# A change to a kernel

A Trainium2 kernel in Tile for eight cores. Each change is traced through the code before it is run; then its result is given, and at the end why.

## The inputs

From the reference program:

~~~python
kernel_name = 'mk_macaron_d1_jaxref_r4_59a0f5'
~~~

The reference program's inputs, by name, type and shape, before any split over the cores:

~~~text
L0_attn_x: bfloat16 [8, 1024, 256]
L0_attn_W: bfloat16 [256, 256]
L0_attn_k_norm_w: bfloat16 [16]
L0_attn_o_norm_w: bfloat16 [256]
L0_attn_o_norm_b: bfloat16 [256]
L0_attn_eta_raw: bfloat16 [16]
L0_attn_lam_logit: bfloat16 [16]
L0_ffn_wf: bfloat16 [256, 256]
L0_ffn_uf: bfloat16 [256, 256]
L0_ffn_bf: bfloat16 [256]
L0_ffn_wi: bfloat16 [256, 256]
L0_ffn_ui: bfloat16 [256, 256]
L0_ffn_bi: bfloat16 [256]
L0_ffn_wc: bfloat16 [256, 256]
L0_ffn_uc: bfloat16 [256, 256]
L0_ffn_bc: bfloat16 [256]
L0_ffn_wo: bfloat16 [256, 256]
L0_ffn_uo: bfloat16 [256, 256]
L0_ffn_bo: bfloat16 [256]
L0_ffn_in_c: bfloat16 [256]
~~~

## The kernel

This version passes the check below.

~~~python
import numpy as np
import ml_dtypes
import concourse.bass as bass
import concourse.tile as tile
from concourse import mybir
from concourse.libnrt import PhysicalAddress, get_dma_mask_from_physical, logical_to_physical_core_id
BF = mybir.dt.bfloat16
F32 = mybir.dt.float32
I32 = mybir.dt.int32
ALU = mybir.AluOpType
ACTF = mybir.ActivationFunctionType
GROUPS = [list(range(8))]
EPS_RMS = float(np.finfo(np.float32).eps)
def input_shard_spec():
    return {"L0_attn_x": (None, ("core_a", "core_b", "hbm"), None)}
def _consts():
    p = np.arange(128)
    bf, f, s, o = {}, {}, {}, {}
    bf["ident"] = np.eye(128)
    bf["neg"] = -np.eye(128)
    bf["m8"] = p[:, None] // 16 == np.arange(8)[None, :]
    bf["i32"] = p[:, None] % 32 == np.arange(32)[None, :]
    bf["s0"] = p[:, None] % 32 - 16 == np.arange(16)[None, :]
    bf["aug"] = (p[:, None] == np.arange(128)[None, :]) & (p[:, None] % 32 >= 16)
    f["m8"] = p[:, None] // 16 == np.arange(8)[None, :]
    f["m4"] = p[:, None] // 32 == np.arange(4)[None, :]
    f["h4"] = (p[:, None] // 16) % 4 == np.arange(4)[None, :]
    h = np.arange(16)
    s["ohbh"] = p[None, :] % 16 == h[:, None]
    s["oh4"] = p[None, :] // 32 == h[:, None] % 4
    s["hq"] = h[:, None] // 4 == np.arange(4)[None, :]
    s["id16"] = np.eye(16)
    s["ones"] = np.ones((16, 128))
    m = np.arange(33)
    j = p % 32
    to = np.zeros((33, 16, 128))
    for i in range(16):
        to[:, i, :] = (32 - m[:, None] == 16 + i - j[None, :]) & (j[None, :] < 16)
    o["to"] = to.reshape(33, 2048)
    o["e1"] = 32 - m[:, None] == j[None, :] + 1
    o["e2"] = 32 - m[:, None] == 31 - j[None, :]
    return bf, f, s, o
def _pack(d, dt):
    offs, arrs, o = {}, [], 0
    for k, v in d.items():
        offs[k] = (o, v.shape[1])
        arrs.append(v.astype(np.float32))
        o += v.shape[1]
    return np.ascontiguousarray(np.concatenate(arrs, 1).astype(dt)), offs
class K:
    pass
def kernel(tc, ins, outs):
    with tc.sbuf_pool(name="pers", bufs=1) as pp:
        _body(tc, tc.nc, pp, ins, outs)
def _body(tc, nc, pp, ins, outs):
    V, S, P, G = nc.vector, nc.scalar, nc.tensor, nc.gpsimd
    mm = nc.tensor.matmul
    packs = [_pack(d, t) for d, t in zip(_consts(), (ml_dtypes.bfloat16, np.float32, np.float32, ml_dtypes.bfloat16))]
    drams = [nc.inline_tensor(a, name=f"cst{i}") for i, (a, _) in enumerate(packs)]
    bg_aug = nc.inline_tensor(np.ascontiguousarray(np.tile(_consts()[0]["aug"], (1, 48)).astype(ml_dtypes.bfloat16)), name="bg_aug")
    bg_zero = nc.inline_tensor(np.zeros((1, 8192), ml_dtypes.bfloat16), name="bg_zero")
    ctile = [pp.tile(list(packs[i][0].shape), (BF, F32, F32)[i], name=f"cst{i}") for i in range(3)]
    def C(i, k):
        o, n = packs[i][1][k]
        return ctile[i][:, o:o + n]
    def copy(eng, out, in_, scale=None):
        if eng is S:
            S.activation(out, in_, ACTF.Copy, **({} if scale is None else {"scale": scale}))
        elif scale is None:
            eng.tensor_copy(out, in_)
        else:
            eng.tensor_scalar(out, in_, scale, None, op0=ALU.mult)
    late = []
    ylast, op_ = [], [None]
    def after(a, b, sync=False):
        tc.add_manual_dep(a.ins, b.ins.name, mybir.DependencyInfo(mybir.DependencyClass.Sync if sync else mybir.DependencyClass.NoSync, mybir.DependencyReason.DATA), reason="order")
    alt = [0]
    def evac(out, in_):
        alt[0] ^= 1
        copy(S if alt[0] else V, out, in_)
    x0 = pp.tile([128, 8, 256], BF, name="x0")
    X1 = pp.tile([128, 8, 256], BF, name="X1")
    x1b = pp.tile([128, 8, 256], BF, name="x1b")
    wT = {k: pp.tile([128, 2, 256], BF, name=f"T_{k}") for k in
          ("wi", "wc", "wf", "ui", "uc", "uf", "wo", "uo", "W")}
    nat = {}
    ident = C(0, "ident")
    tb = K()
    c0 = pp.tile([128, 2], BF, name="c0")
    TU = pp.tile([128, 16, 16], BF, name="TU")
    TO = pp.tile([128, 16, 16], BF, name="TO")
    W1 = pp.tile([128, 16, 16], BF, name="W1")
    W2 = pp.tile([128, 16, 16], BF, name="W2")
    LAM = pp.tile([128, 4, 4, 16], BF, name="LAM")
    onw = pp.tile([128, 256], BF, name="onw")
    onb = pp.tile([128, 256], BF, name="onb")
    rhs16 = pp.tile([128, 16], BF, name="rhs16")
    mw4 = pp.tile([128, 4], F32, name="mw4")
    bbc = pp.tile([128, 16], F32, name="bbc")
    epsr = pp.tile([128, 1], F32, name="epsr")
    nhalf = pp.tile([128, 8], F32, name="nhalf")
    dummy = pp.tile([128, 1], F32, name="dummy")
    OTbs = [pp.tile([128, 8, 16, 64], BF, name=f"OTb{h}") for h in range(2)]
    Ktms = [pp.tile([128, 4, 64, 16], BF, name=f"Ktm{h}") for h in range(2)]
    Mbs = [pp.tile([128, 48, 4, 32], BF, name=f"Mb{h}") for h in range(2)]
    Eb = pp.tile([128, 28, 4, 32], BF, name="Eb")
    Sall = pp.tile([128, 8, 64], BF, name="Sall")
    aug = C(0, "aug").rearrange("p (a y) -> p a y", a=4)[:, :, 16:32]
    xr_ = ins["L0_attn_x"][:, :, :].rearrange("b p d -> p b d")
    IN = {"W": "L0_attn_W"}
    def src(k):
        return ins[IN.get(k, "L0_ffn_" + k)]
    def rstd(pool, mv, eps, name, pw=True):
        n = mv.shape[1]
        if pw:
            r = pool.tile([128, 2, n], F32, name=f"r_{name}")
            G.tensor_scalar(r[:, 0], mv[:, :, 1], eps, None, op0=ALU.add)
            G.tensor_tensor(r[:, 1], r[:, 0], nhalf[:, 0:n], op=ALU.pow)
            return r[:, 1]
        t = pool.tile([128, 6, n], F32, name=f"rt_{name}")
        v, y, a, h, p, r = (t[:, k] for k in range(6))
        V.tensor_scalar(v, mv[:, :, 1], eps, None, op0=ALU.add)
        V.tensor_scalar(y.bitcast(I32), v.bitcast(I32), -0.5, float(0x5F3759DF), op0=ALU.mult, op1=ALU.add)
        for k in range(2):
            dst = h if k == 0 else r
            src_ = y if k == 0 else h
            V.tensor_tensor(a, src_, src_, op=ALU.mult)
            V.tensor_tensor(a, a, v, op=ALU.mult)
            V.tensor_scalar(a, a, -0.5, 1.5, op0=ALU.mult, op1=ALU.add)
            V.tensor_tensor(dst, a, src_, op=ALU.mult)
        return r
    def stats(pool, srcs, name):
        n = len(srcs)
        st = pool.tile([128, n, 6], F32, name=f"st_{name}")
        mv = pool.tile([128, n, 2], F32, name=f"mv_{name}")
        for k, a in enumerate(srcs):
            V.bn_stats(st[:, k, :], a)
            V.bn_aggr(mv[:, k, :], st[:, k, :])
        return mv
    natp = tc.sbuf_pool(name="nat", bufs=1)
    np_ = natp.__enter__()
    oh = np_.tile(list(packs[3][0].shape), BF, name="oh")
    def OH(k):
        o, n = packs[3][1][k]
        return oh[:, o:o + n]
    def loadw(k, eng):
        nat[k] = np_.tile([128, 2, 256], BF, name=f"n_{k}")
        eng.dma_start(out=nat[k][:], in_=src(k)[:, :].rearrange("(mc p) i -> p mc i", p=128))
    warm = np_.tile([128, 512], BF, name="warm")
    V.memset(warm[:], 0.0)
    hd = np_.tile([16, 3], BF, name="hd")
    cin = np_.tile([128, 2], BF, name="cin")
    nc.sync.dma_start(out=x0[:, 0:2, :], in_=xr_[:, 0:2, :])
    S.dma_start(out=ctile[0][:], in_=drams[0][:, :])
    for k in ("wi", "ui", "wc", "uc"):
        loadw(k, nc.sync)
    for k in ("wf", "uf"):
        loadw(k, nc.sync)
    nc.sync.dma_start(out=x0[:, 2:8, :], in_=xr_[:, 2:8, :])
    for k in ("wo", "uo", "W"):
        loadw(k, nc.sync)
    V.memset(nhalf[:], -0.5)
    V.memset(epsr[:], EPS_RMS)
    for w, bnm in (("wi", "bi"), ("wc", "bc"), ("wf", "bf"), ("wo", "bo")):
        G.dma_start(out=wT[w][127:128, 1, :], in_=ins["L0_ffn_" + bnm][:].unsqueeze(0))
    with nc.allow_non_contiguous_dma(reason="tiny"):
        G.dma_start(out=cin[:], in_=ins["L0_ffn_in_c"][:].rearrange("(m p) -> p m", p=128))
        for k, nm in enumerate(("L0_attn_lam_logit", "L0_attn_eta_raw", "L0_attn_k_norm_w")):
            G.dma_start(out=hd[:, k:k + 1], in_=ins[nm][:].unsqueeze(1))
    G.dma_start(out=ctile[2][:], in_=drams[2][:, :])
    G.dma_start(out=oh[:], in_=drams[3][:, :])
    G.dma_start(out=ctile[1][:], in_=drams[1][:, :])
    G.dma_start(out=onw[:], in_=ins["L0_attn_o_norm_w"][:].partition_broadcast(128))
    last_in = G.dma_start(out=onb[:], in_=ins["L0_attn_o_norm_b"][:].partition_broadcast(128))
    def backgrounds():
        for c in range(8):
            G.memset(OTbs[0][:, c:c + 1].rearrange("p a b c -> p (a b c)").bitcast(F32), 0.0)
        for h in range(2):
            for c in range(4):
                G.memset(Ktms[h][:, c].rearrange("p b c -> p (b c)").bitcast(F32), 0.0)
        G.tensor_scalar(onw[:], onw[:], 2.0, None, op0=ALU.mult)
        G.tensor_scalar(onb[:], onb[:], 2.0, None, op0=ALU.mult)
        G.tensor_copy(Sall[:, 0, :].rearrange("p (g e) -> p g e", g=4), C(0, "s0").unsqueeze(1).to_broadcast([128, 4, 16]))
    for h in range(2):
        after(nc.sync.dma_start(out=Mbs[h][:].rearrange("p n a y -> p (n a y)"), in_=bg_aug[:, :]), last_in, True)
    nc.sync.dma_start(out=Eb[:].rearrange("p n a y -> p (n a y)"), in_=bg_aug[:, 0:28 * 128])
    nc.sync.dma_start(out=OTbs[1][:].rearrange("p a b c -> p (a b c)"), in_=bg_zero[:, :].flatten().partition_broadcast(128))
    def transpose_w(psp, k, eng, fold):
        ps = psp.tile([128, 512], F32, name="tp", tag="ps")
        for kc in range(2):
            for mc in range(2):
                o = ps[:, kc * 256 + mc * 128:kc * 256 + mc * 128 + 128]
                first = kc == 0 and mc == 0
                last = kc == 1 and mc == 1
                if fold:
                    mm(o, nat[k][:, mc, 255:256].to_broadcast([128, 128]), C(0, "neg"), start=first, stop=False)
                mm(o, nat[k][:, mc, kc * 128:kc * 128 + 128], ident, start=first and not fold, stop=last)
        if fold:
            copy(eng, wT[k][:, 0, :], ps[:, 0:256])
            copy(eng, wT[k][0:127, 1, :], ps[0:127, 256:512])
        else:
            copy(eng, wT[k][:].rearrange("p a b -> p (a b)"), ps[:])
    tbl = {}
    def tables_a(psp):
        t = np_.tile([16, 8], F32, name="hv")
        lam, oml, b = t[:, 0:1], t[:, 1:2], t[:, 3:4]
        S.activation(lam, hd[:, 0:1], ACTF.Sigmoid)
        S.activation(oml, hd[:, 0:1], ACTF.Sigmoid, scale=-1.0)
        S.activation(t[:, 2:3], hd[:, 1:2], ACTF.Tanh)
        G.tensor_tensor(b, oml, t[:, 2:3], op=ALU.mult)
        G.tensor_scalar(b, b, 1.0 / 16.0, None, op0=ALU.mult)
        G.tensor_tensor(t[:, 4:5], hd[:, 2:3], hd[:, 2:3], op=ALU.mult)
        Pd = np_.tile([16, 33], F32, name="Pd")
        sq = np_.tile([16, 6], F32, name="sq")
        G.memset(Pd[:, 32:33], 1.0)
        G.tensor_copy(Pd[:, 31:32], lam)
        G.tensor_copy(sq[:, 0:1], lam)
        for k in range(1, 6):
            G.tensor_tensor(sq[:, k:k + 1], sq[:, k - 1:k], sq[:, k - 1:k], op=ALU.mult)
            n = 1 << k
            w = min(n, 33 - n)
            G.tensor_scalar(Pd[:, 33 - n - w:33 - n], Pd[:, 33 - w:33], sq[:, k:k + 1], None, op0=ALU.mult)
        rh = np_.tile([16, 96], F32, name="rh")
        G.tensor_copy(rh[:, 0:16], C(2, "id16"))
        G.tensor_scalar(rh[:, 16:32], C(2, "id16"), b, None, op0=ALU.mult)
        G.tensor_scalar(rh[:, 32:48], C(2, "id16"), t[:, 4:5], None, op0=ALU.mult)
        G.tensor_scalar(rh[:, 48:63], Pd[:, 17:32], b, None, op0=ALU.mult)
        G.tensor_scalar(rh[:, 64:68], C(2, "hq"), Pd[:, 0:1], None, op0=ALU.mult)
        G.tensor_copy(rh[:, 63:64], t[:, 4:5])
        Vp = np_.tile([128, 31], BF, name="Vp")
        G.memset(Vp[:], 0.0)
        G.tensor_scalar(rhs16[:, 0:8], C(0, "m8"), 1.0 / 16.0, None, op0=ALU.mult)
        tbl.update(t=t, Pd=Pd, rh=rh, Vp=Vp)
    def tables_b(psp):
        t, Pd, rh, Vp = (tbl[k] for k in ("t", "Pd", "rh", "Vp"))
        ps = psp.tile([128, 512], F32, name="tp", tag="ps")
        mm(ps[0:33, 0:32], Pd[:], rh[:, 0:32], start=True, stop=True)
        mm(ps[:, 32:64], C(2, "ones"), rh[:, 16:48], start=True, stop=True)
        mm(ps[:, 64:80], C(2, "ohbh"), rh[:, 48:64], start=True, stop=True)
        mm(ps[:, 80:84], C(2, "oh4"), rh[:, 64:68], start=True, stop=True)
        PT = np_.tile([33, 32], BF, name="PT")
        hb = np_.tile([128, 52], F32, name="hb")
        V.tensor_copy(PT[:], ps[0:33, 0:32])
        V.tensor_copy(hb[:], ps[:, 32:84])
        w2row, vv, w2col, l32 = hb[:, 16:32], hb[:, 32:47], hb[:, 47:48], hb[:, 48:52]
        G.tensor_copy(bbc[:], hb[:, 0:16])
        ps2 = psp.tile([128, 512], F32, name="tp", tag="ps")
        for i in range(16):
            mm(ps2[:, i * 16:i * 16 + 16], OH("to")[:, i * 128:i * 128 + 128], PT[:, 16:32], start=True, stop=True)
        mm(ps2[:, 256:272], OH("e1"), PT[:, 0:16], start=True, stop=True)
        mm(ps2[:, 272:288], OH("e2"), PT[:, 16:32], start=True, stop=True)
        V.tensor_copy(TO[:], ps2[:, 0:256].rearrange("p (i h) -> p i h", i=16))
        e12 = np_.tile([128, 2, 16], F32, name="e12")
        V.tensor_copy(e12[:], ps2[:, 256:288].rearrange("p (a h) -> p a h", a=2))
        G.tensor_copy(Vp[:, 0:15], vv)
        for i in range(16):
            V.tensor_copy(TU[:, i, :], Vp[:, 15 - i:31 - i])
        G.tensor_copy(W1[:], e12[:, 0, :].unsqueeze(2).to_broadcast([128, 16, 16]))
        G.tensor_tensor(W2[:], e12[:, 1, :].unsqueeze(2).to_broadcast([128, 16, 16]),
                        w2row.unsqueeze(1).to_broadcast([128, 16, 16]), op=ALU.mult)
        for hq in range(4):
            G.tensor_scalar(LAM[:, hq], C(0, "i32")[:, 0:16].unsqueeze(1).to_broadcast([128, 4, 16]), l32[:, hq:hq + 1], None, op0=ALU.mult)
        G.tensor_scalar(rhs16[:, 8:16], C(0, "m8"), w2col, None, op0=ALU.mult)
        G.tensor_scalar(mw4[:], C(1, "h4"), w2col, None, op0=ALU.mult)
    XG = (("wi", "ui", 0), ("wf", "uf", 1), ("wc", "uc", 2))
    def ffn(ph, stages, early, hooks, finish):
        with tc.sbuf_pool(name=f"f{ph}", bufs=1) as sp, tc.sbuf_pool(name=f"g{ph}", bufs=2) as wk, \
                tc.psum_pool(name=f"pg{ph}", bufs=1) as pg, tc.psum_pool(name=f"ph{ph}", bufs=4) as php:
            xn = sp.tile([128, 8, 256], BF, name="xn")
            xT = sp.tile([128, 8, 2, 128], BF, name="xT")
            cfin = sp.tile([128, 2, 128], BF, name="cfin")
            V.memset(xn[:, :, 255:256], 1.0)
            def tr(b):
                ps = php.tile([128, 512], F32, name="tr", tag="ps")
                for kc in range(2):
                    mm(ps[:, kc * 128:kc * 128 + 128], xn[:, b, kc * 128:kc * 128 + 128], ident, start=True, stop=True)
                copy(S, xT[:, b].rearrange("p k q -> p (k q)"), ps[:, 0:256])
            def warmup(n, t, dep=None):
                wps = pg.tile([128, 512], F32, name="warm", tag="pc1")
                for k in range(n):
                    op = mm(wps[:], t[:, 0:128], t, start=True, stop=True)
                    if dep is not None:
                        after(op, dep)
            if ph == 1:
                warmup(6, warm[:])
            st = stages(xn, sp, php)
            next(st)
            if ph == 2:
                warmup(22, wT["W"][:].rearrange("p a b -> p (a b)"), ylast[0])
            if early is not None:
                early(php)
            next(st)
            tr(0)
            gc = []
            for s in range(2):
                g = wk.tile([128, 256], BF, name="gc", tag=f"gc{s}")
                V.tensor_copy(g[:, 128:256].rearrange("p (a b) -> p a b", a=2), c0[:].unsqueeze(2).to_broadcast([128, 2, 64]))
                gc.append(g)
            tr(1)
            next(st)
            hp = []
            def hpart(q):
                ps = php.tile([128, 512], F32, name="h", tag="ps")
                for e in range(2):
                    for kc in range(2):
                        mm(ps[:, e * 256:e * 256 + 256], xT[:, 2 * q + e, kc, :], wT["wo"][:, kc, :],
                           start=(e == 0 and kc == 0), stop=False)
                hp.append(ps)
            for t in range(8):
                for s in range(2):
                    pf = pg.tile([128, 256], F32, name="pf", tag=f"pf{s}")
                    pc = pg.tile([128, 128], F32, name="pc", tag=f"pc{s}")
                    def part(which, r):
                        for w, u, g in (XG[2], XG[0], XG[1]):
                            for mc in range(2):
                                o = pc[:, mc * 64:mc * 64 + 64] if g == 2 else pf[:, g * 128 + mc * 64:g * 128 + mc * 64 + 64]
                                for kc in range(2):
                                    st = which == 0 and g != 1 and mc == 0 and kc == 0
                                    en = which == 1 and g != 0 and mc == 1 and kc == 1
                                    mm(o, wT[(w, u)[which]][:, kc, mc * 128:mc * 128 + 128], r(kc), start=st, stop=en)
                    part(0, lambda kc: xT[:, t, kc, s * 64:s * 64 + 64])
                    part(1, lambda kc: gc[s][:, 128 + kc * 64:192 + kc * 64])
                    sg = wk.tile([128, 256], BF, name="sg", tag=f"sg{s}")
                    S.activation(gc[s][:, 0:128], pc[:], ACTF.Tanh)
                    S.activation(sg[:], pf[:], ACTF.Sigmoid)
                    pr = wk.tile([128, 256], BF, name="pr", tag=f"pr{s}")
                    V.tensor_tensor(pr[:], sg[:], gc[s][:], op=ALU.mult)
                    if t < 7:
                        g = wk.tile([128, 256], BF, name="gc", tag=f"gc{s}")
                        V.tensor_tensor(g[:, 128:256], pr[:, 0:128], pr[:, 128:256], op=ALU.add)
                        gc[s] = g
                    else:
                        V.tensor_tensor(cfin[:, :, s * 64:s * 64 + 64], pr[:, 0:128].rearrange("p (a b) -> p a b", a=2),
                                        pr[:, 128:256].rearrange("p (a b) -> p a b", a=2), op=ALU.add)
                if t + 2 < 8:
                    tr(t + 2)
                if t == 0:
                    for _ in st:
                        pass
                if t in hooks:
                    hooks[t](php)
                if t >= 6:
                    hpart(2 * t - 12)
                    hpart(2 * t - 11)
            for q in range(4):
                for kc in range(2):
                    mm(hp[q][:], cfin[:, kc, :], wT["uo"][:, kc, :].unsqueeze(1).to_broadcast([128, 2, 256]),
                       start=False, stop=(kc == 1))
                hh = wk.tile([128, 512], BF, name="hh", tag="hh")
                S.activation(hh[:], hp[q][:], ACTF.Tanh)
                finish(q, hh)
    def stages1(xn, sp, php):
        def prep(bs):
            n = f"l{bs[0]}"
            mv = stats(sp, [x0[:, b, :] for b in bs], n)
            r = rstd(sp, mv, 1e-5, n, bs[0] > 2)
            for k, b in enumerate(bs):
                V.tensor_scalar(xn[:, b, 0:255], x0[:, b, 0:255], mv[:, k, 0:1], r[:, k:k + 1], op0=ALU.subtract, op1=ALU.mult)
        prep([0, 1])
        yield
        yield
        prep([2, 3])
        yield
        prep([4, 5, 6, 7])
    def early(psp):
        for n, (k, fold) in enumerate((("wi", 1), ("ui", 0), ("wc", 1), ("uc", 0), ("wf", 1), ("uf", 0))):
            transpose_w(psp, k, V if k in ("ui", "uc") else S, fold)
        V.tensor_copy(c0[:], cin[:])
    def hook_x1b(psp):
        V.tensor_scalar(x1b[:], x0[:], 2.0, None, op0=ALU.mult)
    def hook(*fs):
        return lambda p: [f(p) for f in fs]
    hooks1 = {0: hook(tables_a, lambda p: backgrounds()), 1: lambda p: transpose_w(p, "wo", S, 1), 2: lambda p: transpose_w(p, "uo", S, 0),
              3: lambda p: transpose_w(p, "W", S, 0), 4: tables_b, 5: hook_x1b}
    def fin1(q, hh):
        o = slice(2 * q, 2 * q + 2)
        V.tensor_tensor(X1[:, o, :].rearrange("p a b -> p (a b)"), hh[:], x1b[:, o, :].rearrange("p a b -> p (a b)"), op=ALU.add)
    ffn(1, stages1, early, hooks1, fin1)
    S.activation(dummy[:], X1[:, 7, 0:1], ACTF.Sqrt, bias=epsr[:], scale=0.0)
    natp.__exit__(None, None, None)
    tailp = tc.sbuf_pool(name="tail", bufs=1)
    tl = tailp.__enter__()
    HT = tl.tile([128, 32, 128], BF, name="HT")
    pay = tl.tile([128, 8, 64], BF, name="pay")
    Er = tl.tile([128, 8, 64], BF, name="Er")
    Sin = tl.tile([128, 8, 64], BF, name="Sin")
    def masked(out, in_, m, eng=None):
        copy(eng or V, out, in_, m)
    def half(hb, sp, wk, ps_):
        bs = slice(4 * hb, 4 * hb + 4)
        n = f"{hb}"
        def T_(shape, name, tag=None, dt=BF):
            return sp.tile(shape, dt, name=name + n, tag=(tag or name) + n)
        def bank(name):
            return ps_.tile([128, 512], F32, name=name + n, tag="ps")
        OTb, Ktm, Mb = OTbs[hb], Ktms[hb], Mbs[hb]
        mv = stats(sp, [X1[:, 4 * hb + k, :] for k in range(4)], "a" + n)
        r = rstd(sp, mv, 4e-5, "a" + n)
        xn = T_([128, 4, 256], "axn")
        for k in range(4):
            V.tensor_scalar(xn[:, k, :], X1[:, 4 * hb + k, :], mv[:, k, 0:1], r[:, k:k + 1], op0=ALU.subtract, op1=ALU.mult)
        yield
        xT = T_([128, 4, 2, 128], "axT")
        sq = T_([128, 4, 2, 128], "asq", tag="asq")
        xps = []
        for k2 in range(2):
            ps = bank("xt")
            for k in range(2):
                for kc in range(2):
                    mm(ps[:, (k * 2 + kc) * 128:(k * 2 + kc) * 128 + 128], xn[:, 2 * k2 + k, kc * 128:kc * 128 + 128], ident, start=True, stop=True)
            S.activation(sq[:, 2 * k2:2 * k2 + 2].rearrange("p a b c -> p (a b c)"), ps[:], ACTF.Square)
            xps.append(ps)
        pss = bank("ss")
        for k in range(8):
            mm(pss[:, k * 16:k * 16 + 16], sq[:, k // 2, k % 2, :], rhs16[:], start=True, stop=True)
        sv = pss[:, 0:128].rearrange("p (k a h) -> p k a h", k=8, a=2)
        sk = T_([128, 8, 8], "sk", dt=F32)
        rk = T_([128, 64], "rk", dt=F32)
        S.activation(sk[:], sv[:, :, 0, :], ACTF.Sqrt, bias=epsr[:])
        if hb == 1:
            S.activation(dummy[:], sk[:, 0, 0:1], ACTF.Sigmoid)
        V.reciprocal(rk[:], sk[:].rearrange("p a b -> p (a b)"))
        kk = T_([128, 8, 8], "kk", dt=F32)
        S.activation(kk[:], sv[:, :, 1, :], ACTF.Copy)
        for k2 in range(2):
            copy(S, xT[:, 2 * k2:2 * k2 + 2].rearrange("p a b c -> p (a b c)"), xps[k2][:])
        kp = T_([128, 64, 16], "kp")
        kpf = kp[:].rearrange("p (b h) d -> p b (h d)", b=4)
        KT = T_([128, 8, 128], "KT")
        Db = T_([128, 64, 8, 16], "Db")
        KTm = Db[:].rearrange("p a b c -> p (a b c)")[:, 0:4096].rearrange("p (a k q) -> p a k q", a=4, k=8)
        for k2 in range(2):
            pr = slice(32 * k2, 32 * k2 + 32)
            V.tensor_tensor(kp[:, pr], xn[:, 2 * k2:2 * k2 + 2].rearrange("p b (h d) -> p (b h) d", d=16),
                            rk[:, pr].unsqueeze(2).to_broadcast([128, 32, 16]), op=ALU.mult)
            ps = bank("kt")
            for k in range(2):
                for kc in range(2):
                    mm(ps[:, (k * 2 + kc) * 128:(k * 2 + kc) * 128 + 128], kpf[:, 2 * k2 + k, kc * 128:kc * 128 + 128], ident, start=True, stop=True)
            copy(S, KT[:, 4 * k2:4 * k2 + 4].rearrange("p a b -> p (a b)"), ps[:])
        yield
        for a in range(4):
            masked(KTm[:, a], KT[:], mw4[:, a:a + 1], (V, V, S, V)[a])
        NG = T_([128, 32, 64], "NG")
        for g in range(2):
            gp = [bank("gr") for _ in range(2)]
            for a in range(4):
                for c in range(4):
                    for q in range(2):
                        s = slice(64 * q, 64 * q + 64)
                        mm(gp[q][32 * c:32 * c + 32, a * 128:a * 128 + 128], KT[s, 4 * g + a, 32 * c:32 * c + 32],
                           KTm[s, :, 4 * g + a, 32 * c:32 * c + 32], start=True, stop=True)
            for q in range(2):
                out = NG[:].rearrange("k i (g a q e) -> k g q a e i", g=2, a=4, q=2)[:, g, q]
                copy((S, V)[q], out, gp[q][:].rearrange("k (a e i) -> k a e i", a=4, e=4))
        yield
        T = T_([128, 16, 16, 4], "T", tag="KT")
        idv = ident.rearrange("k (a c h j) -> k a h c j", a=2, c=2, h=2)
        for ig in range(2):
            ps = bank("un")
            pv = ps[:].rearrange("p (i u j) -> p i u j", i=8, u=4)
            for k in range(8):
                for hf in range(2):
                    for c2 in range(2):
                        mm(pv[64 * c2:64 * c2 + 64, k, 2 * hf:2 * hf + 2], NG[:, 16 * hf + ig * 8 + k, :], idv[:, c2, hf], start=True, stop=True)
            V.tensor_tensor(T[:, ig * 8:ig * 8 + 8].rearrange("p i j u -> p i u j"), pv,
                            TU[:, ig * 8:ig * 8 + 8].unsqueeze(2).to_broadcast([128, 8, 4, 16]), op=ALU.mult)
        V.memset(T[:].rearrange("p i j u -> p (i j) u")[:, 0:256:17, :], 1.0)
        yield
        OT = T_([128, 16, 64], "OT", tag="asq")
        G.tensor_tensor(OT[:].rearrange("k i (b h) -> k i b h", b=4), NG[:, 16:32].rearrange("k i (b h) -> k i b h", b=4),
                        TO[:].unsqueeze(2).to_broadcast([128, 16, 4, 16]), op=ALU.mult)
        for c in range(4):
            nc.sync.dma_start(out=OTb[32 * c:32 * c + 16, 2 * c + 1], in_=OT[32 * c:32 * c + 16])
        R = T_([128, 64, 32], "R")
        Kt = T_([128, 64, 16], "Kt")
        w1 = W1[:].unsqueeze(1).to_broadcast([128, 4, 16, 16])
        w2 = W2[:].unsqueeze(1).to_broadcast([128, 4, 16, 16])
        kp4 = kp[:].rearrange("p (b h) d -> p b h d", b=4)
        G.tensor_tensor(R[:].rearrange("p (b h) e -> p b h e", b=4)[:, :, :, 0:16], kp4, w1, op=ALU.mult)
        late.append(G.tensor_tensor(Kt[:].rearrange("p (b h) d -> p b h d", b=4), kp4, w2, op=ALU.mult))
        for c in range(4):
            q = slice(32 * c, 32 * c + 32)
            nc.sync.dma_start(out=Ktm[q, c], in_=Kt[q])
        F = T_([128, 64], "F", dt=F32)
        G.tensor_copy(F[:].rearrange("p (a b) -> p a b", a=8), kk[:])
        for f in (rk, rk):
            G.tensor_tensor(F[:], F[:], f[:], op=ALU.mult)
        G.tensor_tensor(F[:].rearrange("p (b h) -> p b h", b=4), F[:].rearrange("p (b h) -> p b h", b=4),
                        bbc[:].unsqueeze(1).to_broadcast([128, 4, 16]), op=ALU.mult)
        G.tensor_scalar(F[:], F[:], 1.0, None, op0=ALU.add)
        for k2 in range(2):
            ps = bank("st")
            for k in range(2):
                for kc in range(2):
                    mm(ps[:, k * 256:k * 256 + 256], xT[:, 2 * k2 + k, kc, :], wT["W"][:, kc, :],
                       start=(k == 0 and kc == 0), stop=(k == 1 and kc == 1))
            copy(S, R[:, 32 * k2:32 * k2 + 32, 16:32], ps[:].rearrange("p (h d) -> p h d", d=16))
        yield
        for k in range(1, 15):
            ni, nj = 15 - k, k
            tmp = wk.tile([128, 256], BF, name="tmp", tag="tmp" + n)
            tv = tmp[:, 0:ni * nj * 4].rearrange("p (i j u) -> p i j u", i=ni, j=nj)
            V.tensor_tensor(tv, T[:, k + 1:16, k, :].unsqueeze(2).to_broadcast([128, ni, nj, 4]),
                            T[:, k, 0:k, :].unsqueeze(1).to_broadcast([128, ni, nj, 4]), op=ALU.mult)
            V.tensor_tensor(T[:, k + 1:16, 0:k, :], T[:, k + 1:16, 0:k, :], tv, op=ALU.add)
            yield
        tq = T_([128, 16, 2, 2, 16], "tq", tag="axn")
        Dd = T_([128, 64, 16], "Dd", tag="axT")
        for c1 in range(2):
            copy((S, V)[c1], tq[:, :, c1], T[:].rearrange("p i j (h c) -> p i c h j", c=2)[:, :, c1])
        for ig in range(2):
            ps = bank("bk")
            for k in range(8):
                for c2 in range(2):
                    s = slice(64 * c2, 64 * c2 + 64)
                    mm(ps[s, k * 64:k * 64 + 64], tq[s, ig * 8 + k].rearrange("p c h j -> p (c h j)"), ident[s, s], start=True, stop=True)
            copy(S, Dd[:, :, ig * 8:ig * 8 + 8].rearrange("p q i -> p i q"), ps[:].rearrange("p (i q) -> p i q", i=8))
        for u in range(8):
            masked(Db[:, :, u, :], Dd[:], C(1, "m8")[:, u:u + 1], (V, V, S, V, V, S, V, V)[u])
        yield
        H = T_([128, 64, 32], "H", tag="NG")
        HF = R
        MT = T_([128, 4, 16, 16], "MT", tag="kp")
        Zs, Vs = {}, {}
        Dl = Db[:].rearrange("k p u i -> k p (u i)")
        Ol = OTb[:].rearrange("k u i p -> k p (u i)")
        def apply(lhs, rhs, k):
            ps = bank("ap")
            for p in range(16):
                mm(ps[:, p * 32:p * 32 + 32], lhs[:, 16 * k + p], rhs(p), start=True, stop=True)
            return ps[:].rearrange("p (a b) -> p a b", b=32)
        def a1(k):
            z = apply(Dl, lambda p: R[:, 16 * k + p, :], k)
            Zs[k] = wk.tile([128, 16, 32], BF, name="Zs", tag="Zs" + n)
            copy(S, Zs[k][:], z)
        def a2(k):
            z = apply(Ol, lambda p: Zs[k][:, p, :], k)
            Vs[k] = wk.tile([128, 16, 32], BF, name="Vs", tag="Vs" + n)
            V.tensor_tensor(Vs[k][:], z, R[:, 16 * k:16 * k + 16, :], op=ALU.add)
        def a3(k):
            z = apply(Dl, lambda p: Vs[k][:, p, :], k)
            copy(S, H[:, 16 * k:16 * k + 16, :], z)
            G.tensor_tensor(HF[:, 16 * k:16 * k + 16, :], H[:, 16 * k:16 * k + 16, :],
                            F[:, 16 * k:16 * k + 16].unsqueeze(2).to_broadcast([128, 16, 32]), op=ALU.mult)
        tr_ps = {}
        def trans(k):
            if k % 2 == 0:
                tr_ps[0] = bank("tn")
                mm(tr_ps[0][:], ident, LAM[:].rearrange("p a b c -> p (a b c)").unsqueeze(1).to_broadcast([128, 2, 256]), start=True, stop=False)
            ps = tr_ps[0]
            for p in range(16):
                r, g = p % 4, (k % 2) * 4 + p // 4
                mm(ps[32 * r:32 * r + 32, g * 64:g * 64 + 64], H[:, 16 * k + p, :], Ktm[:, :, 16 * k + p, :],
                   start=False, stop=(k % 2 == 1 and p >= 12))
            if k % 2 == 1:
                g0 = (k // 2) * 8
                copy(V, MT[:, :, g0:g0 + 8, :], ps[:].rearrange("p (g c y) -> p c g y", g=8, c=4))
        a1(0)
        yield
        a1(1)
        yield
        for k in range(4):
            a2(k)
            yield
            if k + 2 < 4:
                a1(k + 2)
                yield
            a3(k)
            yield
            if k > 0:
                trans(k - 1)
                yield
        trans(3)
        yield
        for a in range(4):
            masked(Mb[:, :, a, 0:16], MT[:, 0:3].rearrange("p c g y -> p (c g) y"), C(1, "m4")[:, a:a + 1], (V, V, S, V)[a])
        Ml = Mb[:].rearrange("p n a y -> p n (a y)")
        Pc = [None]
        Pb = [None]
        PbT = Db[:].rearrange("p a b c -> p (a b c)").rearrange("p (c g a y) -> p c g a y", c=4, g=16, a=4)
        yield
        for c in range(3):
            ps = bank("ch")
            for g in range(16):
                mm(ps[:, g * 32:g * 32 + 32], Ml[:, c * 16 + g], C(0, "i32") if c == 0 else Pc[c][:, g, :], start=True, stop=True)
            pc = T_([128, 16, 64], f"P{c}", tag=("KT", "axn", "axT")[c])[:, :, 0:32]
            copy(S, pc, ps[:].rearrange("p (g y) -> p g y", g=16))
            Pc.append(pc)
            yield
        for a in range(4):
            masked(PbT[:, 2, :, a, :], Pc[3], C(1, "m4")[:, a:a + 1])
        ps = bank("py")
        for g in range(16):
            mm(ps[:, g * 16:g * 16 + 16], PbT[:, 2, g].rearrange("p a y -> p (a y)"), MT[:, 3, g, :], start=True, stop=True)
        copy(S if hb == 0 else V, pay[:, bs, :].rearrange("p b e -> p (b e)"), ps[:, 0:256])
        yield "pay"
        for g4 in range(4):
            ps = bank("ht")
            for k in range(4):
                g = g4 * 4 + k
                mm(ps[:, k * 128:k * 128 + 128], HF[:, 4 * g:4 * g + 4, :].rearrange("p a b -> p (a b)"), ident, start=True, stop=True)
            evac(HT[:, 16 * hb + 4 * g4:16 * hb + 4 * g4 + 4, :].rearrange("p g t -> p (g t)"), ps[:])
            yield
        for c in range(1, 4):
            if c < 3:
                for a in range(4):
                    masked(PbT[:, c - 1, :, a, :], Pc[c], C(1, "m4")[:, a:a + 1], (V, S, V, V)[a])
            ps = bank("hh")
            q = slice(32 * c, 32 * c + 32)
            for g in range(16):
                mm(ps[:, g * 32:g * 32 + 32], PbT[:, c - 1, g].rearrange("p a y -> p (a y)"), HT[:, 16 * hb + g, q], start=True, stop=True)
            evac(HT[:, 16 * hb:16 * hb + 16, q], ps[:].rearrange("p (g t) -> p g t", g=16))
            yield
    with tc.sbuf_pool(name="att", bufs=1) as sp, tc.sbuf_pool(name="atw", bufs=2) as wk, tc.psum_pool(name="aps0", bufs=4) as pa0, tc.psum_pool(name="aps1", bufs=4) as pa1:
        gens = [half(0, sp, wk, pa0), half(1, sp, wk, pa1)]
        for g in gens:
            while next(g) != "pay":
                pass
        cctx = tc.collective(replica_groups=GROUPS, shared_outs=[Er[:], Sin[:]], sems=2)
        cc = cctx.__enter__()
        inc = cc.remote_dma_broadcast_einops(Er[:], pay[:], remote_sem=cc.sems[0], rearrange="R p S f -> S p R f")
        cc.wait_inc(cc.sems[0], inc, acquire=[Er[:]])
        for b in range(8):
            op = G.tensor_tensor(x1b[:, b, :], X1[:, b, :], onb[:], op=ALU.add)
            after(op, late[0])
        for g in gens:
            for _ in g:
                pass
        for a in range(4):
            masked(Eb[:, :, a, 0:16], Er[:, 0:7, :].rearrange("p q (g y) -> p (q g) y", g=4), C(1, "m4")[:, a:a + 1])
        for q in range(7):
            ps = pa0.tile([128, 512], F32, name="pf", tag="ps")
            for g in range(4):
                mm(ps[:, g * 16:g * 16 + 16], Eb[:, q * 4 + g].rearrange("p a y -> p (a y)"), Sall[:, q, g * 16:g * 16 + 16], start=True, stop=True)
            copy(V, Sall[:, q + 1, :], ps[:, 0:64])
        inc = cc.remote_dma_broadcast_einops(Sin[:], Sall[:], remote_sem=cc.sems[1], rearrange="R p S f -> S p R f")
        cc.wait_inc(cc.sems[1], inc, acquire=[Sin[:]])
        cctx.__exit__(None, None, None)
    gatp = tc.sbuf_pool(name="gat", bufs=1)
    gp = gatp.__enter__()
    x2 = gp.tile([128, 8, 256], BF, name="x2")
    Sb = gp.tile([128, 32, 4, 16], BF, name="Sb")
    every = [gp.tile([128, 8, 512], BF, name=f"every{q}") for q in range(4)]
    for a in range(4):
        masked(Sb[:, :, a, :], Sin[:].rearrange("p b (g e) -> p (b g) e", g=4), C(1, "m4")[:, a:a + 1], (V, S)[a % 2])
    ypsum = {}
    def stages2(xn, sp, php):
        G2 = ([0, 1], [2, 3], [4, 5, 6, 7])
        yns = {}
        def pa(bs):
            n, b0 = len(bs), bs[0]
            yb = []
            for k in range(0, n, 2):
                ps = php.tile([128, 512], F32, name="y", tag="ps")
                for e in range(2):
                    for hq in range(4):
                        g = (b0 + k + e) * 4 + hq
                        op = mm(ps[:, e * 256 + hq * 64:e * 256 + hq * 64 + 64], HT[:, g, :], Sb[:, g].rearrange("p a e -> p (a e)"), start=True, stop=True)
                    yb.append(ps[:, e * 256:e * 256 + 256])
            op_[0] = op
            mv = stats(sp, yb, f"y{b0}")
            r = rstd(sp, mv, 1e-5, f"y{b0}")
            nm = sp.tile([128, n], F32, name=f"nm{b0}")
            V.scalar_tensor_tensor(nm[:], mv[:, :, 0], -1.0, r, op0=ALU.mult, op1=ALU.mult)
            yn = yns[b0] = sp.tile([128, n, 256], BF, name=f"yn{b0}")
            for k in range(n):
                S.activation(yn[:, k, :], yb[k], ACTF.Identity, bias=nm[:, k:k + 1], scale=r[:, k:k + 1])
        def pb(bs):
            n, b0 = len(bs), bs[0]
            yn = yns[b0]
            for k in range(0, n, 2):
                bsl = slice(b0 + k, b0 + k + 2)
                V.tensor_tensor(yn[:, k:k + 2], yn[:, k:k + 2], onw[:].unsqueeze(1).to_broadcast([128, 2, 256]), op=ALU.mult)
                V.tensor_tensor(x2[:, bsl, :], yn[:, k:k + 2], x1b[:, bsl, :], op=ALU.add)
            mv = stats(sp, [x2[:, b, :] for b in bs], f"z{b0}")
            r = rstd(sp, mv, 4e-5, f"z{b0}")
            for k, b in enumerate(bs):
                V.tensor_scalar(xn[:, b, 0:255], x2[:, b, 0:255], mv[:, k, 0:1], r[:, k:k + 1], op0=ALU.subtract, op1=ALU.mult)
        for g in G2:
            pa(g)
        ylast.append(op_[0])
        yield
        pb(G2[0])
        yield
        pb(G2[1])
        yield
        pb(G2[2])
    xo = x0
    def fin2(q, hh):
        o = slice(2 * q, 2 * q + 2)
        V.tensor_tensor(hh[:], hh[:], x2[:, o, :].rearrange("p a b -> p (a b)"), op=ALU.add)
        V.tensor_scalar(xo[:, o, :].rearrange("p a b -> p (a b)"), hh[:], 0.5, None, op0=ALU.mult)
    for q in range(4):
        for k in range(4):
            G.memset(every[q][:, 2 * k:2 * k + 2].rearrange("p r f -> p (r f)").bitcast(F32), 0.0)
    ffn(2, stages2, None, {}, fin2)
    xv = xo[:].rearrange("p (q e) d -> p q (e d)", q=4)
    with tc.collective(replica_groups=GROUPS, shared_outs=[e[:] for e in every], sems=4) as cc:
        for arm in tc.SwitchCoreId([mybir.EngineType.Pool], n=512):
            r = arm.logical % 8
            ps = arm.pa.phys
            p0 = logical_to_physical_core_id(arm.logical % 128 - r, arm.node_id_4, trn_type="TRN2")
            to, me = PhysicalAddress.from_phys(p0), PhysicalAddress.from_phys(ps)
            if r == 0:
                cc.wait_entry_barrier(synchronizes=[every[0][:]])
                continue
            reach = get_dma_mask_from_physical(ps % 128, p0 % 128)
            av = [e for e in range(16) if reach >> e & 1]
            mask = sum(1 << av[(4 * r + k) % len(av)] for k in range(4))
            for q in range(4):
                cc.remote_dma(every[q][:, r, :], xv[:, q], remote_sem=cc.sems[q], pid=to.pnc, routing_id=to.rid, dma_engine_mask=mask)
                for own in (0xffff, 0x0fff):
                    cc.remote_sem_update(cc.sems[q], pid=me.pnc, routing_id=me.rid, dma_engine_mask=own)
        for q in range(4):
            cc.wait_inc(cc.sems[q], 28, acquire=[every[q][:]])
    for q in range(4):
        ov = outs[0][2 * q:2 * q + 2, :, :].rearrange("b (r p) d -> p r b d", p=128)
        nc.sync.dma_start(out=ov[:, 0], in_=xv[:, q].rearrange("p (b d) -> p b d", b=2))
        for r in range(1, 8):
            (nc.sync, nc.scalar)[r % 2].dma_start(out=ov[:, r], in_=every[q][:, r, :].rearrange("p (b d) -> p b d", b=2))
    gatp.__exit__(None, None, None)
    tailp.__exit__(None, None, None)
~~~

## The check

Each version is built for the chip and then run in the instruction-level simulator with its race detector on. The run must end, and the outputs must be finite and agree with the reference within bounds. A version can fail by a data race, a semaphore race, a deadlock, NaN or inf, wrong values, a read of memory that it has not written, or a refusal by the build. The simulator fills memory that was never written with NaN and refuses most reads of bytes that still belong to an earlier tile. Tile gives a tile its slot at its first write; tiles of one tag take their slots in the order in which the code first writes them, while other ready work may be reordered; a deadlock over slots is found when the kernel is built.

## Change 1, to the kernel above

~~~diff
--- before.py
+++ after.py
@@ -286,7 +286,7 @@
             st = stages(xn, sp, php)
             next(st)
             if ph == 2:
-                warmup(22, wT["W"][:].rearrange("p a b -> p (a b)"), ylast[0])
+                warmup(22, wT["W"][:].rearrange("p a b -> p (a b)"), ylast[-1])
             if early is not None:
                 early(php)
             next(st)
@@ -334,9 +334,7 @@
                                         pr[:, 128:256].rearrange("p (a b) -> p a b", a=2), op=ALU.add)
                 if t + 2 < 8:
                     tr(t + 2)
-                if t == 0:
-                    for _ in st:
-                        pass
+                next(st, None)
                 if t in hooks:
                     hooks[t](php)
                 if t >= 6:
@@ -646,19 +644,18 @@
         masked(Sb[:, :, a, :], Sin[:].rearrange("p b (g e) -> p (b g) e", g=4), C(1, "m4")[:, a:a + 1], (V, S)[a % 2])
     ypsum = {}
     def stages2(xn, sp, php):
-        G2 = ([0, 1], [2, 3], [4, 5, 6, 7])
-        yns = {}
+        yns, ybs = {}, {}
         def pa(bs):
             n, b0 = len(bs), bs[0]
-            yb = []
-            for k in range(0, n, 2):
-                ps = php.tile([128, 512], F32, name="y", tag="ps")
-                for e in range(2):
-                    for hq in range(4):
-                        g = (b0 + k + e) * 4 + hq
-                        op = mm(ps[:, e * 256 + hq * 64:e * 256 + hq * 64 + 64], HT[:, g, :], Sb[:, g].rearrange("p a e -> p (a e)"), start=True, stop=True)
-                    yb.append(ps[:, e * 256:e * 256 + 256])
-            op_[0] = op
+            for b in bs:
+                if b % 2 == 0:
+                    ybs[b // 2] = php.tile([128, 512], F32, name="y", tag="ps")
+                    for e in range(2):
+                        for hq in range(4):
+                            g = (b + e) * 4 + hq
+                            ylast.append(mm(ybs[b // 2][:, e * 256 + hq * 64:e * 256 + hq * 64 + 64], HT[:, g, :],
+                                            Sb[:, g].rearrange("p a e -> p (a e)"), start=True, stop=True))
+            yb = [ybs[b // 2][:, (b % 2) * 256:(b % 2) * 256 + 256] for b in bs]
             mv = stats(sp, yb, f"y{b0}")
             r = rstd(sp, mv, 1e-5, f"y{b0}")
             nm = sp.tile([128, n], F32, name=f"nm{b0}")
@@ -669,23 +666,24 @@
         def pb(bs):
             n, b0 = len(bs), bs[0]
             yn = yns[b0]
-            for k in range(0, n, 2):
-                bsl = slice(b0 + k, b0 + k + 2)
-                V.tensor_tensor(yn[:, k:k + 2], yn[:, k:k + 2], onw[:].unsqueeze(1).to_broadcast([128, 2, 256]), op=ALU.mult)
-                V.tensor_tensor(x2[:, bsl, :], yn[:, k:k + 2], x1b[:, bsl, :], op=ALU.add)
+            bsl = slice(b0, b0 + n)
+            V.tensor_tensor(yn[:], yn[:], onw[:].unsqueeze(1).to_broadcast([128, n, 256]), op=ALU.mult)
+            V.tensor_tensor(x2[:, bsl, :], yn[:], x1b[:, bsl, :], op=ALU.add)
             mv = stats(sp, [x2[:, b, :] for b in bs], f"z{b0}")
             r = rstd(sp, mv, 4e-5, f"z{b0}")
             for k, b in enumerate(bs):
                 V.tensor_scalar(xn[:, b, 0:255], x2[:, b, 0:255], mv[:, k, 0:1], r[:, k:k + 1], op0=ALU.subtract, op1=ALU.mult)
-        for g in G2:
+        for g in ([0], [1], [2, 3], [4, 5], [6, 7]):
             pa(g)
-        ylast.append(op_[0])
-        yield
-        pb(G2[0])
-        yield
-        pb(G2[1])
-        yield
-        pb(G2[2])
+            if g[0] in (1, 2):
+                pb([g[0] - 1])
+        yield
+        yield
+        pb([2, 3])
+        yield
+        pb([4, 5])
+        yield
+        pb([6, 7])
     xo = x0
     def fin2(q, hh):
         o = slice(2 * q, 2 * q + 2)
~~~

### Trace

1. The hunks in order.
 - Hunk 1: the phase-2 warmup takes its dependency from `ylast[-1]` instead of `ylast[0]`.
 - Hunk 2: the recurrence loop calls `next(st, None)` on every trip `t`, where it drained the generator at `t == 0`. This affects both phases.
 - Hunk 3: `pa` keeps its PSUM tiles in `ybs[b // 2]` (tag `ps` of `php`), creates one only for an even `b`, and appends every matmul to `ylast`.
 - Hunk 4: `pb` works on its whole group at once. The groups become [0], [1], [2,3], [4,5], [6,7], with `pb([0])` and `pb([1])` moved before the first yield. The yields are rearranged. Tiles st, mv, r, nm and yn are named by the new `b0` values.

2. Hunk 1: is `ylast[-1]` the last y matmul when it is read? `next(st)` stops at the first yield, after all five `pa` calls. Appends happen at b = 0, 2, 4, 6, eight each, so 32 entries. The last is b = 6, e = 1, hq = 3, hence g = 31. The old `ylast[0]` held that same matmul. Phase 1 does not evaluate the expression, because `if ph == 2` guards it. The warmup matmuls go to tag `pc1` and depend only on an earlier TensorE matmul, so the manual edge points backwards and cannot close a cycle.

3. Hunk 2, phase 1: does `st` still name the generator inside the loop? `part` assigns `st = which == 0 and ...`, but `part` is its own function, so that name is local to it. The trips run as follows: the first next does `prep([0, 1])`, the second does nothing, the third does `prep([2, 3])`, and t = 0 does `prep([4, 5, 6, 7])` and ends. From t = 1 to 7 the default None is returned. At t = 0 the call still stands after `tr(2)` and before `hooks[0]`, so phase 1 emits the same sequence as before.

4. Hunk 2, phase 2: is each `xn[:, b]` written before `tr(b)` in code order?
 - First next: `pa([0])`, `pa([1])`, `pb([0])`, `pa([2,3])`, `pb([1])`, `pa([4,5])`, `pa([6,7])`. The test `g[0] in (1, 2)` gives `pb([0])` and `pb([1])`.
 - Second next: nothing lies between the first two yields. `tr(0)` and `tr(1)` then read blocks 0 and 1, both done.
 - Third next: `pb([2, 3])`. At t = 0, `tr(2)` reads block 2, then next runs `pb([4, 5])`.
 - At t = 1, `tr(3)` reads block 3, then next runs `pb([6, 7])` and ends.
 - At t = 2, 3, 4 and 5, `tr(4)` to `tr(7)` read blocks written by then.
 
 Column 255 still comes from `V.memset(xn[:, :, 255:256], 1.0)`. No transpose runs ahead of its producer.

5. Are the `pa` indices right? For b = 0, e = 0, hq = 0, g = 0; for b = 0, e = 1, g = 4..7, block 1's groups. `pa([1])` creates nothing and takes `ybs[0][:, 256:512]`. For `pa([2,3])`, b = 2 creates `ybs[1]` with g = 8..15 and b = 3 takes its upper half. For b = 6, g = 24..31. This is the old mapping, so block b gets HT and Sb groups 4b..4b+3. `yns` keys are 0, 1, 2, 4, 6, and the `pb` calls look up exactly those.

6. Shapes with n = 1: `mv` is [128, 1, 2], `mv[:, :, 0]` and `r[:, 1]` are [128, 1], and `nm` is [128, 1]. `nhalf[:, 0:1]` matches. The bias `nm[:, 0:1]` and scale `r[:, 0:1]` are per-partition columns. In `pb`, `onw[:].unsqueeze(1)` broadcasts to [128, 1, 256], equal to `yn`; `x2[:, 0:1, :]` and `x1b[:, 0:1, :]` agree. Pool (GpSimd) receives only SBUF operands, `mv`, `r` and `nhalf`; PSUM is read by `V.bn_stats` and `S.activation`.

7. Names in `sp` with bufs=1: `st_y0, st_y1, st_y2, st_y4, st_y6`, the z versions, and the mv, r, nm and yn tiles are all distinct, so no slot is shared between live tiles. The yn tiles total 512 + 512 + 3 × 1024 = 4096 bytes, as before. Fourteen further small tiles are added. A rough sum with pers near 110 kB, tail 11 kB, gat 41 kB, and the ffn pools near 21 kB stays far below the 208 KiB usable.

8. PSUM slots: `php` has 4 buffers. The four `ybs` tiles fill them, and `tr(0)` takes the first to be released. `ybs[0]` is last read by the activation of `pa([1])`, which precedes `tr(0)` in code and needs nothing from `tr`. The later y tiles are likewise read only inside `pa`. Holding them in a dictionary adds no instruction. The four `pg` tags and four `ps` slots make 8 banks, unchanged. No slot wait points forward.

9. A new overlap exists: can ScalarE and VectorE read bank `ybs[0]` at once? `pa([0])` activates columns 0:256 on ScalarE, and `pa([1])` runs `V.bn_stats` on columns 256:512 of the same bank, with no data edge between them. Before, both bn_stats fed the rstd that every activation of the pair needed. The Trainium skill's PSUM page says a read against a read in one bank × quadrant also collides. However, both accesses go to one PSUM tile, and Tile tracks banks: any same-bank pair from two engines within a tensor is serialized. So the bn_stats waits for the activation. The matmuls for both halves are issued before the first read, so no later `start=True` write enters that bank under a reader.

10. Buffer reuse in `pb([0])`, placed before `pa([2,3])`: it reads `x1b`, written by GpSimd before the collective ended, and `onw`, set in phase 1. It writes `x2` block 0, new in `gat`, and `xn` block 0. Tile sees all these as tile accesses. `fin2` reads `x2[:, o, :]` after all blocks are written, since t = 1 emits the last. The arithmetic per block is unchanged.

11. Weighing: no fault was reached in ordering, shapes, slots or values. The riskiest new access is the VectorE read of `ybs[0][:, 256:512]` beside the ScalarE read of its other half, closed by Tile's same-bank serialization within the one tile of `ybs[b // 2] = php.tile(...)`. The forecast is a pass.

Verdict before the run: it passes the check (chance of passing: 88 in 100).

### Result

The version passed the check.

## Why change 1 passed

A near version read memory that it had not written, or went out of bounds:

~~~text
concourse.bass_interp.WorkerFailure: Worker process crashed during simulation: 1 (exit code 1), 2 (exit code 1), 3 (exit code 1), 4 (exit code 1), 5 (exit code 1), 6 (exit code 1), 7 (exit code 1), 8 (exit code 1)
Worker 1 raised RuntimeError: Attempt to read data for sbuf tensor xn_2786 (id: 232) accessed memory that's potentially conflicting with
- Dd1_2078 (line 391, id: 212)
- P21_2484 (line 391, id: 225)
~~~

From that version to this one:

~~~diff
--- before.py
+++ after.py
@@ -680,5 +680,4 @@
         yield
         yield
-        yield
         pb([2, 3])
         yield
~~~

The easiest place to break is the count of yields in `stages2` against the calls that advance it. The rule, from the code, is that the `V.tensor_scalar` on `xn[:, b, 0:255]` must be emitted before `tr(b)`, because nothing else writes those columns. `V.memset(xn[:, :, 255:256], 1.0)` covers column 255 only.

Two calls of `next(st)` stand before `tr(0)`, a third after `tr(1)`, and `next(st, None)` runs once per trip, after `tr(t + 2)`. With two yields before `pb([2, 3])`, the third call emits it, and t = 0 then reads block 2 in `tr(2)`. `pb([4, 5])` follows at t = 0 and `pb([6, 7])` at t = 1, before `tr(4)` at t = 2 and `tr(6)` at t = 4.

The near version has one more bare `yield` there. Its third call emits nothing, so `tr(2)` at t = 0 reads columns 0:255 of block 2 before any write. The message fits: `xn_2786` still conflicts with `Dd1_2078` and `P21_2484`, tiles of the closed `att` pool. It names no instruction, but only `tr` reads `xn`, and in the near version block 2 is the only block that a `tr` reaches before its write, so the reader is `tr(2)`. In the original loop, the third call emitted `pb(G2[1])`, and the drain at t = 0 emitted the last group.

On a chip. No chip run of this version is shown, and a pass in the simulator leaves that open.

The trace in hindsight. The forecast was right. Step 4 decided it: it counted each advance of the generator against each `tr(b)`, which is exactly what the near version gets wrong. Step 2's "depend only on an earlier TensorE matmul" leaves out that the phase-2 warmup matmuls also read `wT["W"]`, written in phase 1, which is an edge that points backwards too. Recounted against the code: 32 entries in `ylast` ending at g = 31, fourteen further small tiles, 4096 bytes of yn, and 4 + 4 = 8 PSUM banks all hold. The pass settles step 8's doubt about slots, since a deadlock over slots is found when the kernel is built. Step 9's doubt about `ybs[0]` being read by two engines is answered by Tile's same-bank serialization. Step 7's space sum was rough but no left-out line carried the verdict.

To carry over. When a generator's stages are spread over loop trips, number every `next` and every `yield`, and check that each block's writer is emitted before the trip that reads it; one surplus bare `yield` delays every later stage.
